# A change to a kernel

A Trainium2 kernel in raw Bass. Each change is traced through the code before it is run; then its result is given, and at the end why.

## The inputs

From the reference program:

~~~python
kernel_name = 'mk_gnn_resnorm_d4_gnn_r32_d0b686'
~~~

The reference program's inputs, by name, type and shape:

~~~text
x: float32 [3125, 256]
src: int32 [50000]
dst: int32 [50000]
edge_attr_3: float32 [50000, 3]
edge_weight: float32 [50000]
L0_gnn_weight: float32 [512, 256]
L0_gnn_bias: float32 [256]
L1_gnn_W: float32 [256, 256]
L1_gnn_a_src: float32 [8, 32]
L1_gnn_a_dst: float32 [8, 32]
L1_gnn_edge_W: float32 [256, 3]
L1_gnn_edge_b: float32 [256]
L1_gnn_bias: float32 [256]
L2_gnn_W_gcn: float32 [256, 64]
L2_gnn_b_gcn: float32 [64]
L2_gnn_g0: float32 [64]
L2_gnn_beta0: float32 [64]
L2_gnn_W1: float32 [64, 256]
L2_gnn_a_src1: float32 [4, 64]
L2_gnn_a_dst1: float32 [4, 64]
L2_gnn_b1: float32 [256]
L2_gnn_g1: float32 [256]
L2_gnn_beta1: float32 [256]
L2_gnn_W2: float32 [256, 256]
L2_gnn_a_src2: float32 [4, 64]
L2_gnn_a_dst2: float32 [4, 64]
L2_gnn_b2: float32 [256]
L2_gnn_g2: float32 [256]
L2_gnn_beta2: float32 [256]
L3_gnn_l0_w1: float32 [256, 256]
L3_gnn_l0_b1: float32 [256]
L3_gnn_l0_g1: float32 [256]
L3_gnn_l0_be1: float32 [256]
L3_gnn_l0_w2: float32 [256, 256]
L3_gnn_l0_b2: float32 [256]
L3_gnn_l0_g2: float32 [256]
L3_gnn_l0_be2: float32 [256]
L3_gnn_l1_w1: float32 [256, 256]
L3_gnn_l1_b1: float32 [256]
L3_gnn_l1_g1: float32 [256]
L3_gnn_l1_be1: float32 [256]
L3_gnn_l1_w2: float32 [256, 256]
L3_gnn_l1_b2: float32 [256]
L3_gnn_l1_g2: float32 [256]
L3_gnn_l1_be2: float32 [256]
L3_gnn_l2_w1: float32 [256, 256]
L3_gnn_l2_b1: float32 [256]
L3_gnn_l2_g1: float32 [256]
L3_gnn_l2_be1: float32 [256]
L3_gnn_l2_w2: float32 [256, 256]
L3_gnn_l2_b2: float32 [256]
~~~

## The kernel

This version passes the check below. Parts that the changes do not touch are left out, as marked.

~~~python
from contextlib import ExitStack
import concourse.bass as bass
from concourse import mybir
P = 128
N = 3125
NT = 25
NP = NT * P
E = 50000
ET = 392
EB, EQ = 4, 98
S = ET + NT - 1
SB, SQ = 4, 104
UN, HU = 16, 8
# ... lines 14 to 22 left out
HOLD, GRP = 8, 5
# ... lines 24 to 33 left out
GW = 272
# ... lines 35 to 38 left out
L0H = 4
QUADS = ET // L0H
FIRST = 12
WT = NT + 1
WCOLS = [2048, NP - 2048]
W_ZERO = 1280
QU = 4
# ... lines 46 to 55 left out
AX = mybir.AxisListType
# ... lines 57 to 61 left out
def build(nc, a):
    with ExitStack() as ctx:
# ... lines 64 to 69 left out
        shared_sb = sb("shared_sb", [P, 5 * HU * GW])
# ... lines 71 to 89 left out
        counts = sb("counts", [P, S], F16)
        carry_d = sb("carry_d", [EQ, NC])
        src_x = sb("src_x", [P, S], I32)
        src_xf, adj_xf, adj_f, w_xf, w_sum = [early_sb[:, j * S:(j + 1) * S] for j in range(5)]
# ... lines 94 to 96 left out
        lo_hot = sb("lo_hot", [P, UN // QU, P], BF16)
        not_lo = sb("not_lo", [P, QU, NT], BF16)
        lane_t = sb("lane_t", [P, 1])
        drel = sb("drel", [P, S])
# ... lines 101 to 104 left out
        with_first = sb("with_first", [SQ, SB, P])
        with_last = sb("with_last", [SQ, SB, P])
# ... lines 107 to 112 left out
        ident = sb("ident", [P, P])
        before = sb("before", [P, P])
        ones = sb("ones", [P, P])
# ... lines 116 to 137 left out
        apart = flat_p[:, 2176:2176 + 2 * QU * P].rearrange("p (h e) -> p h e", h=2)
# ... lines 139 to 141 left out
        flat_a = accum[:, :, :].rearrange("p t w -> p (t w)")
# ... lines 143 to 162 left out
        first_keys, last_keys = flat_o[0:8, 1024:1024 + S], flat_o[0:8, 1440:1440 + S]
# ... lines 164 to 169 left out
        neigh_t = flat_a[:, 0:NT * D].rearrange("p (t c n) -> p t c n", t=NT, c=DC)
        neigh_w = flat_a[:, 0:2 * NP].rearrange("p (c n) -> p c n", c=DC)
        w_ring = [resid_sb[:, 0:3 * WCOLS[0]].rearrange("p (r n) -> p r n", r=3),
                  score_sb[:, NT * GW:NT * GW + 3 * WCOLS[1]].rearrange("p (r n) -> p r n", r=3)]
# ... lines 174 to 181 stand in the diff
        def edge_rows(j):
            return flat_k[0:EQ, j * EB * P:(j + 1) * EB * P].rearrange("p (b e) -> p b e", b=EB)
        adj_d, adj_s, adj_c, adj_p, adj_n = [edge_rows(j).bitcast(I32) for j in range(5)]
        adj_row, adj_m, adj_t = edge_rows(5), edge_rows(6), edge_rows(7)
        prev_i = flat_k[0:EQ, 8 * EB * P:8 * EB * P + 1].bitcast(I32)
        prev_f = flat_k[0:EQ, 8 * EB * P + EB:8 * EB * P + EB + 1]
        carry_j = flat_k[0:EQ, 8 * EB * P + 2 * EB:8 * EB * P + 2 * EB + 1]
        carry_at = flat_k[0:EQ, 8 * EB * P + 3 * EB:8 * EB * P + 3 * EB + 1].bitcast(I32)
        weights_l1 = flat_k[:, 3456:3456 + 2 * GW].rearrange("p (c w) -> p c w", c=2)
# ... lines 191 to 199 stand in the diff
        ends_at = onehot[:, :, :].rearrange("p u w -> p (u w)").bitcast(BF16)[:, 0:2 * CW].rearrange("p (r w) -> p r w", r=2)
        peak_n = score_sb[:, NT * GW + S * 8:NT * GW + S * 8 + NT * 8].rearrange("p (t h) -> p t h", t=NT)
# ... lines 202 to 211 left out
        own_tmp = shared_sb[:, 0:GRP * D].rearrange("p (t h d) -> p t h d", t=GRP, h=4)
        sums_t = resid_sb[:, 0:2 * NP].rearrange("p (c n) -> p c n", c=2)
        crest_gcn = flat_pk[0:EQ, 2240:2240 + 64]
        h_gin = shared_sb[:, 0:NT * 3 * D // 2].bitcast(BF16).rearrange("p (t m d) -> p t m d", t=NT, m=3)
        c_gin = shared_sb[:, NT * 3 * D // 2:NT * 3 * D // 2 + 2 * EQ].rearrange("p (c w) -> p c w", c=2)
# ... lines 217 to 222 stand in the diff
        t_lo1 = dram("t_lo1", (S + UN, P), BF16)
        t_lo = dram("t_lo", ((S + UN) // QU, P, P), BF16)
# ... lines 225 to 243 left out
        w_ready = sem("w_ready")
        dv = sem("dv")
# ... lines 246 to 252 stand in the diff
            return [(n + end, c) for n, c in names]
        def by_layer(name, *counts):
            return [(f"{name}{k}", c) for k, c in enumerate(counts)]
        turns = [(n, NT) for n in ("x2", "gcnt", "gatt1", "gatt2", "l2r", "x3", "gint0", "gint1")]
        dense = ("gcn", "gin0", "gin1", "gin2")
        parts = [(f"{c}{n}", 1 if c else (5 if n == "gcn" else NT)) for n in dense for c in ("", "c")]
# ... lines 259 to 263 left out
        shared = [runs("_tp", *turns), runs("_ev", *turns), runs("_mm", *products), runs("_ev", *products),
# ... lines 265 to 268 left out
                  by_layer("segs_done", 4, 4, 4), by_layer("lrelu", 1, 1, 1), by_layer("alpha_sub", 2, 2, 2), by_layer("exp", 3, 2, 2),
                  by_layer("scores", 1, 1, 1), by_layer("ln", NG, NG, NC, NG), by_layer("gin_z", NC, NC, NC), by_layer("gin_h", NC, NC), by_layer("norm", NG, NG, NC, NG),
# ... lines 271 to 277 stand in the diff
                  [("ld_" + n, 16) for n in ("w0", "w1", "gcn")], [("ld_gat1", 80)], [("ld_gat2", 16)] + by_layer("ld_gin", 32, 32, 32),
# ... lines 279 to 285 left out
        def done(name):
            if name not in stage:
                stage[name] = (sem("s_" + name), 0)
            return stage[name][0]
        def count(name, n):
            return done(name), stage[name][1] + n
# ... lines 292 to 330 left out
        def _(sp):
            def put(dst, src, s, **how):
                sp.dma_start(dst, src, **how).then_inc(s, 16)
            put(te_last_i[:, :, :], a["dst2"].rearrange("(b q) e -> q b e", b=EB)[:, :, P - 1:P], done("ld_last"), allow_slow_non_contiguous=True)
            put(adj_d, a["dst2"].rearrange("(q b) e -> q b e", b=EB), done("ld_adj"))
# ... lines 336 to 341 stand in the diff
            put(t_key[0:ET, :].rearrange("(q b) e -> q b e", b=EB), adj_t, done("key_out"))
            put(t_key[ET:S, :], no_key, done("key_out"))
            sp.wait_ge(*count("keys", 1))
            put(t_drel.rearrange("(b q) e -> q b e", b=SB), drow_b, done("key_out"))
            sp.wait_ge(*count("keys", 2))
            put(t_hi.rearrange("(b q) e -> q b e", b=SB), hi_b, done("rows_out"))
            put(t_lo1[0:S, :].rearrange("(b q) e -> q b e", b=SB), lo_rows, done("rows_out"))
            put(t_lo1[S:S + UN, :], lo_rows[0:UN, 0, :], done("rows_out"))
            def on_each(t, first, n):
                return t[bass.ds(first, n), :].rearrange("s e -> (s e)").unsqueeze(0).to_broadcast([P, n * P])
# ... lines 352 to 362 stand in the diff
            for i in range(S // UN + 1):
# ... lines 364 to 368 left out
            for part in range(2):
                first = 0 if part == 0 else WCOLS[0]
                for t in range(WT):
# ... lines 372 to 374 left out
                    elif part == 0:
                        sp.wait_ge(*count("w_landed", QUADS))
                    if t >= 3:
                        sp.wait_ge(*count("w_used", part * NT + t - 2))
                    rows_t = P if t < NT else EQ
                    put(w_ring[part][0:rows_t, t % 3, :], w_rows[t * P:t * P + rows_t, first:first + WCOLS[part]], w_in[3 * part + t % 3])
            def score_rows(k):
# ... lines 382 to 385 left out
                def load_lo(i, h):
                    sp.wait_ge(*count("lo_hot", (2 * (S // UN) + 1) * k + 2 * i + h + 1))
                    sp.sem_inc(done("sp_go"), 1)
                    sp.dma_start(lo_w[:, h, :, :], t_lo[bass.ds(i * (UN // QU) + 2 * h, 2), :, :].rearrange("k p e -> p k e")).then_inc(lo_in[h], 16)
# ... lines 390 to 392 left out
                if k > 0:
                    def fetch_hot(i, q, first=False):
                        if not first:
                            sp.wait_ge(*count("dst_mm", S // QU * k + 8 * i + q - 5))
                        sp.sem_inc(done("sp_go"), 1)
                        sp.dma_start(hot_b[:, q, :, :].rearrange("p n e -> p (n e)"),
                                     t_hot[bass.ds(8 * i + q, 1), :, :].rearrange("a p e -> p (a e)")).then_inc(hot_in[q], 16)
# ... lines 400 to 410 left out
                def keep(i, q):
                    sp.wait_ge(*count("hot_k", 4 * i + q + 2))
                    sp.sem_inc(done("sp_go"), 1)
                    sp.dma_start(t_hot[bass.ds(4 * i + q, 1), :, :].rearrange("a p e -> p (a e)"),
                                 hot_k[:, q % 2, :, :].rearrange("p n e -> p (n e)")).then_inc(hot_kept[q % 2], 16)
                def fetch(i, q):
                    sp.wait_ge(*count("hot_s", 4 * i + q + 1))
                    sp.sem_inc(done("sp_go"), 1)
                    for j, t in enumerate((t_hi, t_drel)):
                        sp.dma_start(wide[:, q, j, :], on_each(t, i * UN + q * QU, QU)).then_inc(wide_in[q], 16)
                def fetch_attr(i, q):
                    sp.wait_ge(*count("attr_clear", 1))
                    sp.wait_ge(*count("enc_free", 4 * i + q + 1))
                    sp.sem_inc(done("sp_go"), 1)
# ... lines 425 to 469 left out
            sp.wait_ge(*count("diag_clear", 1))
# ... lines 471 to 493 left out
            for g in range(NG):
                first, last = GRP * g, min(GRP * g + GRP, whole)
# ... lines 496 to 500 left out
        def _(pool):
            pool.memset(prev_i, -1).then_inc(done("carry_set"), 1)
            pool.memset(flat_a[:, 6400:6400 + D], 0.0).then_inc(done("zeroed"), 1)
            pool.iota(iota[:, :], [[1, CW]], 0, 0, allow_small_or_imprecise_dtypes=True).then_inc(done("iota"), 1)
            pool.iota(iota_p[:, :], [[0, 1]], 0, 1, allow_small_or_imprecise_dtypes=True).then_inc(done("iota"), 1)
            pool.memset(ones[:, :], 1.0).then_inc(done("iota"), 1)
            pool.memset(flat_a[:, 5376:6400], 0.0).then_inc(done("zeroed"), 1)
            pool.wait_ge(*count("te", 1))
            for to, source, landing in ((key_i, a["dst2"], "key_rows"), (srow_i, a["src2"], "src_rows"), (attr_g, a["attr"], "attr_rows")):
                for b in range(SB):
                    pool.indirect_dma_start(to[:, b, :], None, source, bass.IndirectOffsetOnAxis(ap=te_i[:, b:b + 1], axis=0)).then_inc(done(landing), 16)
            pool.sem_inc(done("hot_s"), UN // QU)
            pool.wait_ge(*count("carry_at", 1))
            pool.indirect_dma_start(x_carry, None, a["x_pad"], bass.IndirectOffsetOnAxis(ap=carry_at, axis=0)).then_inc(done("x_carry"), 16)
# ... lines 515 to 521 stand in the diff
                                            None).then_inc((moved + gath)[n % (2 * NACC)], 16)
                    if n >= 2 * NACC and quads_by[n - 2 * NACC] > quads_by[n - 2 * NACC - 1]:
                        pool.sem_inc(done("w_landed"), quads_by[n - 2 * NACC] - quads_by[n - 2 * NACC - 1])
                for n in range(EDGES_T - 2 * NACC, EDGES_T):
                    pool.wait_ge(*written(0, n))
                pool.sem_inc(done("w_landed"), QUADS - quads_by[EDGES_T - 2 * NACC - 1])
            weight_sums()
            def adjacency():
                pool.wait_ge(*count("adj_zero", 16 * CLEAR * NG))
                pool.wait_ge(*count("counts", 1))
# ... lines 532 to 536 left out
            def carry_ends(name, ready):
                pool.wait_ge(*ready)
                for i, n in enumerate(SEQ):
                    if i >= 2:
                        pool.wait_ge(*count("agg_mm_" + name, i - 1))
                    pool.sem_inc(done("pool_go"), 1)
                    pool.tensor_scalar(ends_at[0:EQ, i % 2, :], iota[0:EQ, :], carry_d[:, n:n + 1], None, ALU.is_equal).then_inc(done("ends_" + name), 1)
            def gathers(g, tab, w, ready, n):
                def four(i, c, first=False):
# ... lines 546 to 549 left out
                    pool.sem_inc(done("pool_go"), 1)
# ... lines 551 to 554 left out
                def into(i, h, first=False):
                    pool.wait_ge(idx_ready, (S // HU) * g + (RS // HU) * i + h + 1)
                    pool.sem_inc(done("pool_go"), 1)
                    four(i, 2 * h, first)
                    four(i, 2 * h + 1, first)
                def looked_up():
                    for h in range(2):
                        pool.wait_ge(hot_kept[h], 16 * (S // QU // 2) + 16)
                    pool.wait_ge(*count("sc_dv", 2 + S // QU))
# ... lines 564 to 574 left out
            def gathers_x():
                pool.wait_ge(*count("table1", 16))
                pool.wait_ge(*count("kept", 32))
                for n in range(S // HU):
                    if n >= RG[1] // HU:
                        pool.wait_ge(msg_ready, S + HU * n - RG[1] + HU)
                    for c in (2 * n, 2 * n + 1):
                        if c >= 2:
                            pool.wait_ge(*landed(1, 0, c - 2))
                        pool.sem_inc(done("pool_go"), 1)
                        for u in range(c % 2 * GU, c % 2 * GU + GU):
                            pool.indirect_dma_start(x_rows[n % (RG[1] // HU)][:, u, :], None, table[1],
                                                    bass.IndirectOffsetOnAxis(ap=src_x[:, n * HU + u:n * HU + u + 1], axis=0)).then_inc(gath[c % NACC], 16)
# ... lines 588 to 590 left out
            pool.memset(early_sb[:, :].rearrange("p (u w) -> p u w", w=GW)[:, :, D + 8:D + 9], 1.0).then_inc(done("early_one"), 1)
# ... lines 592 to 595 left out
            for l in range(3):
                carry_ends(f"gin{l}", (step_mm, RS + 3 * S) if l == 0 else count(f"agg_mm_gin{l - 1}", NC))
        @block.tensor
        def _(pe):
            pe.sem_inc(step_mm, RS)
            pe.sem_inc(done("enc_free"), 4)
            pe.sem_inc(done("src_mm"), 2)
            pe.sem_inc(done("dst_mm"), 2)
            tn_regs = [pe.alloc_register(f"pe_tn{u}") for u in range(UN)]
            def turn(name, f_in, src, bank, ready, tiles=range(NT)):
                for t in tiles:
# ... lines 607 to 613 left out
            pe.wait_ge(*count("step_mask", EB))
# ... lines 615 to 619 left out
            mm.then_inc(done("te_ps"), 1)
            for b in range(EB):
                mm = pe.matmul(ps[:, 0, 0:S], ones[0:EQ, :], mask_t[:, b, :], start=(b == 0), stop=(b == EB - 1))
            mm.then_inc(done("te_ps"), 1)
            for b in range(EB):
                mm = pe.matmul(ps[:, 3, 404:404 + NT], ones[0:EQ, :], tiles_le[:, b, :], start=(b == 0), stop=(b == EB - 1))
            mm.then_inc(done("te_ps"), 1)
            pe.wait_ge(*count("adj_rows", 1))
            for b in range(EB):
# ... lines 629 to 646 stand in the diff
                    if t == NT:
                        pe.wait_ge(*count("x_carry", 16))
                    for n, (bank, col, first, w) in enumerate(w_banks[part]):
                        if part == 1 and t == 0:
# ... lines 651 to 655 left out
                        rows_t = P if t < NT else EQ
                        lhs = hrows[:, t, f * P:(f + 1) * P] if t < NT else x_carry[:, f * P:(f + 1) * P]
                        mm = pe.matmul(ps[:, bank, col:col + w], lhs, w_ring[part][0:rows_t, t % 3, first:first + w], start=(t == 0 and col == 0), stop=(t == NT and (part, n) != (1, 2)))
                        if t == NT:
                            mm.then_inc(done("w_out"), 1)
# ... lines 661 to 666 stand in the diff
                n = product_at[kind, t]
                if n < 3:
# ... lines 669 to 999 left out
        def _(act):
            act.sem_inc(done("enc_done"), 2)
            act.sem_inc(done("hot_k"), 1)
            for h in range(2):
                act.sem_inc(hot_kept[h], 16)
            act.wait_ge(*count("zeroed", 2))
# ... lines 1006 to 1037 stand in the diff
            act.dma_start(weights[:, :, 0:D], a["L0_gnn_weight"].rearrange("(c p) n -> p c n", p=P)).then_inc(done("ld_w0"), 16)
            with act.Fori(FIRST // 2, FIRST // 2 + CLEAR * NG // 2) as i:
                for h in range(2):
                    act.dma_start(cells[bass.ds(2 * (i - FIRST // 2) + h, 1), :, :].rearrange("k p w -> p (k w)"), nothing).then_inc(done("adj_zero"), 16)
                    compare(i, h)
# ... lines 1043 to 1046 left out
            def turned(name, p, c, dst, bank=0, tiles=range(NT)):
                for t in tiles:
                    act.wait_ge(*count(name + "_tp", t + 1))
                    act.activation(dst[0:p, 0:c, t * P:(t + 1) * P], ps[0:p, bank + t % 4, 0:c * P].rearrange("p (c n) -> p c n", c=c),
                                   ACT.Copy).then_inc(done(name + "_ev"), 1)
# ... lines 1052 to 1055 left out
            def rows_out(name, w, scale=None, tiles=range(NT)):
                for t in tiles:
                    act.wait_ge(*count(name + "_mm", t + 1))
                    act.activation(hrows[:, t, 0:w], ps[:, 4 + t % 4, 0:w], ACT.Copy,
                                   scale=1.0 if scale is None else scale(t)).then_inc(done(name + "_ev"), 1)
            def encoded():
                with act.Fori(0, S // UN) as i:
                    for q in range(UN // QU):
# ... lines 1064 to 1068 left out
                        act.activation(apart[:, :, :], wide[:, q, :, :], ACT.Abs, bias=iota_m[:, :]).then_inc(done("apart"), 1)
                        act.wait_ge(*count("apart", n + 1))
                        act.wait_ge(hot_kept[q % 2], 8 * (4 * i + q - q % 2) + 16)
                        act.activation(hot_k[:, q % 2, :, :], apart[:, :, :], ACT.Relu, bias=ones[:, 0:1], scale=-1.0).then_inc(done("hot_k"), 1)
                        act.activation(hot_t[:, q % 2, :], apart[:, 1, :], ACT.Relu, bias=ones[:, 0:1], scale=-1.0).then_inc(done("hot_s"), 1)
                        act.wait_ge(*count("dst_used", 4 * i + q + 1))
                        act.wait_ge(*count("enc_free", 4 * i + q + 5))
                        act.activation(enc[:, q * QU:q * QU + QU, :], ps[:, 2:4, :].rearrange("p b (j d) -> p (b j) d", j=2),
                                       ACT.Relu).then_inc(done("enc_done"), 1)
            def index(g, i, h):
                at = place(g, i, h)
                act.activation(idx_a[:, at * HU:at * HU + HU], src_x[:, bass.ds(i * RS + h * HU, HU)], ACT.Copy).then_inc(idx_ready, 1)
            def first_indices(g):
                if g == 1:
                    act.sem_inc(idx_ready, S // HU)
# ... lines 1084 to 1088 left out
            def one_hot(g, i, h):
# ... lines 1090 to 1093 left out
                last.then_inc(done("gaps"), 1)
                act.wait_ge(*count("gaps", turn + 1))
                act.activation(onehot[:, pair, :], onehot[:, pair, :], ACT.Relu, bias=ones[:, 0:1], scale=-1.0).then_inc(oh_ready, 1)
            def edge_weights(g, i, h):
# ... lines 1098 to 1100 left out
                act.activation(around[g][place(g, i, h)][:, :, D:D + 8], alpha[:, now, :], ACT.Copy).then_inc(w_ready, 1)
# ... lines 1102 to 1161 left out
            def split(name, n, src, p0, rest, p1, ready, ahead=None):
                for t in range(n + 1):
                    if ahead is not None:
                        ahead(t)
                    if t < n:
                        act.wait_ge(*ready(t))
                        act.activation(p0(t), src(t), ACT.Copy).then_inc(done("p0_" + name), 1)
                    if t > 0:
                        act.wait_ge(*count("rest_" + name, t))
                        act.activation(p1(t - 1), rest(t - 1), ACT.Copy).then_inc(done("p1_" + name), 1)
            def first_layer_nodes():
# ... lines 1173 to 1181 left out
                def rows_of(g):
                    for t in range(GRP * g, GRP * g + GRP):
                        n = product_at["l1", t]
                        act.wait_ge(*count("node_mm", n + 1))
                        act.activation(hrows[:, t, 0:GW], ps[:, product_bank(n), 0:GW], ACT.Copy).then_inc(done("l1_ev"), 1)
# ... lines 1187 to 1193 stand in the diff
                    act.activation(neigh_w[:, 0, first:first + w], ps[:, bank, col:col + w], ACT.Copy).then_inc(done("w_ev_act"), 1)
                rooted(0)
# ... lines 1196 to 1199 left out
                for n in range(2):
                    bank, col, first, w = w_banks[1][n]
                    act.wait_ge(*count("w_out", 8 + n + 1))
                    act.activation(neigh_w[:, 0, WCOLS[0] + first:WCOLS[0] + first + w], ps[:, bank, col:col + w], ACT.Copy).then_inc(done("w_ev_act"), 1)
# ... lines 1204 to 1230 left out
            act.memzero(weights[:, 1, 0:D]).then_inc(done("diag_clear"), 1)
# ... lines 1232 to 1244 left out
            for g in range(NG):
                if g + 1 < NG:
                    rooted_five(g + 1)
                for t in tiles_of(g):
                    act.wait_ge(*count("x2_tp", t + 1))
                    act.activation(neigh_t[:, t, :, :], ps[:, t % 4, 0:D].rearrange("p (c n) -> p c n", c=DC), ACT.Copy).then_inc(done("x2_ev"), 1)
# ... lines 1251 to 1261 left out
            for j in range(NC + 1):
                if j < NC:
                    n0, w = NODE_CHUNKS[j]
                    act.activation(cols[0:64, 0, n0:n0 + w], cols[0:64, 0, n0:n0 + w], ACT.Identity, bias=bnsc[0:64, 0, 1:2],
                                   scale=bnsc[0:64, 0, 0:1]).then_inc(done("gat_in1"), 1)
# ... lines 1267 to 1326 left out
            def biased(name, dst, bias):
                n = 0
                for n0, w in NODE_CHUNKS:
                    for m in range(DC):
                        act.wait_ge(*count(name, n + 1))
                        act.activation(dst[:, m, n0:n0 + w], ps[:, 4 + n % 4, 0:w], ACT.Identity,
                                       bias=vec(bias, m)).then_inc(done(name + "_ev"), 1)
# ... lines 1334 to 1340 left out
            for l in range(3):
# ... lines 1342 to 1351 left out
                act.activation(c_gin[:, :, :], ps[:, 0:2, P:LAST_W], ACT.Copy).then_inc(done(f"carry_ev_gin{l}"), 1)
# ... lines 1353 to 1370 left out
        def _(dve):
            chain = [0]
            def link(ins):
                chain[0] += 1
# ... lines 1375 to 1381 stand in the diff
            dve.wait_ge(*count("iota", 3))
# ... lines 1383 to 1388 left out
            for b in range(EB):
                link(dve.tensor_scalar(te_last[:, b:b + 1], te_last[:, b:b + 1], iota_p[0:EQ, :], float(EQ * b + 1), ALU.add, ALU.add))
                dve.tensor_scalar(mask_t[:, b, :], iota[0:EQ, 0:S], te_last[:, b:b + 1], None, ALU.is_ge).then_inc(done("step_mask"), 1)
# ... lines 1392 to 1405 left out
            dve.wait_ge(*count("te_ps", 1))
            dve.tensor_copy(te_i[:, :], ps[0:SQ, 1, 0:SB]).then_inc(done("te"), 1)
# ... lines 1408 to 1410 left out
            dve.wait_ge(*count("te_ps", 2))
# ... lines 1412 to 1430 left out
            dve.scalar_tensor_tensor(adj_t, adj_n, float(P * AROW - CW), adj_row, ALU.mult, ALU.add).then_inc(done("adj_rows"), 1)
# ... lines 1432 to 1434 left out
            dve.wait_ge(*count("adj_tp", 1))
# ... lines 1436 to 1438 left out
            dve.tensor_scalar(need_i[:, :], need_f, float(QUADS), None, ALU.min).then_inc(done("need"), 1)
            by_quad = ps[:, 7, 0:ET].rearrange("p (b q) -> p q b", b=EB)
            dve.tensor_copy(w_x[:, 0:ET].rearrange("p (q b) -> p q b", b=EB), ps[:, 3, 0:ET].rearrange("p (b q) -> p q b", b=EB))
# ... lines 1442 to 1447 stand in the diff
            link(dve.tensor_copy(srow, srow_i))
            for b in range(SB):
                link(dve.tensor_scalar(drow[:, b, :], key[:, b, :], pre4[0:SQ, b:b + 1], None, ALU.add))
            dve.tensor_copy(drow_b, drow).then_inc(done("keys"), 1)
# ... lines 1452 to 1456 left out
            dve.tensor_copy(lo_rows, lo_rows_i).then_inc(done("keys"), 1)
            def barrier_of(out):
                link(dve.tensor_scalar(out, out, 1.0, BIG, ALU.subtract, ALU.mult))
            dve.wait_ge(*count("steps_ps", 1))
            dve.tensor_copy(src_xf[:, 0:S], ps[:, 2, 0:S]).then_inc(done("pre"), 1)
            dve.wait_ge(*count("pre", 1))
            def run_starts():
                link(dve.tensor_copy(src_x[:, :], src_xf[:, 0:S]))
                link(dve.memset(reset_f[:, :, 0:1], -BIG))
                link(dve.tensor_tensor(reset_f[:, :, 1:P], key[:, :, 1:P], key[:, :, 0:P - 1], ALU.is_equal))
                barrier_of(reset_f[:, :, 1:P])
            def run_ends():
                link(dve.memset(reset_r[:, :, P - 1:P], -BIG))
                link(dve.tensor_copy(reset_r[:, :, 0:P - 1], reset_f[:, :, 1:P]))
            def step_edge(same, at):
                for b in range(SB):
# ... lines 1473 to 1479 stand in the diff
            def through():
                link(dve.tensor_tensor(through_f[:, :], carry_ok[:, 0:S], last_keys, ALU.mult))
                link(dve.tensor_tensor(through_r[:, :], carry_ok[:, 1:S + 1], last_keys, ALU.mult))
                barrier_of(carry_ok[:, :])
                barrier_of(through_f[:, :])
                barrier_of(through_r[:, :])
            def weight_parts():
                dve.wait_ge(*count("ld_attrw", 16))
                link(dve.tensor_copy(attr_wb[:, :], attr_w[:, :]))
                link(dve.tensor_tensor(attr_w[:, :], attr_w[:, :], attr_wb[:, :], ALU.subtract))
                dve.tensor_copy(attr_wb[32:64, :], attr_w[32:64, :])
                link(dve.tensor_copy(attr_wb[64:AK, :], attr_w[64:AK, :]))
                link(dve.tensor_tensor(attr_w[64:AK, :], attr_w[64:AK, :], attr_wb[64:AK, :], ALU.subtract))
                link(dve.tensor_copy(attr_wb[64:AK, :], attr_w[64:AK, :]))
            def attr_part(m):
# ... lines 1495 to 1542 stand in the diff
                    last = dve.bn_stats(stats[:, t, 0:6], resid[:, t, :])
                link(last)
# ... lines 1545 to 1549 left out
            def centred(k, n, now):
# ... lines 1551 to 1553 left out
                dve.scalar_tensor_tensor(small[:, at, 3], mv[:, at, 0], -1.0, small[:, at, 2], ALU.mult, ALU.mult).then_inc(done(f"ln{k}"), 1)
# ... lines 1555 to 1570 left out
            def node_scores(k, H, name):
                dve.wait_ge(*count(name, NT))
                if H == 8:
# ... lines 1574 to 1579 left out
                    dve.tensor_tensor(src_b8[:, 2, :], src_r8, src_b8[:, 1, :], ALU.subtract).then_inc(done(f"scores{k}"), 1)
                else:
# ... lines 1582 to 1591 left out
                    dve.tensor_tensor(dst_b[:, :, 2, :], dst_r, dst_b[:, :, 1, :], ALU.subtract).then_inc(done(f"scores{k}"), 1)
            def edge_scores(k, H):
                def lo_compare(i, h):
                    dve.wait_ge(lo_in[h], 16 * ((S // UN + 1 - h) * k + i + 1))
                    dve.wait_ge(*count("src_mm", 4 * (S // UN) * k + 4 * i + 2 * h))
                    dve.tensor_scalar(lo_hot[:, 2 * h:2 * h + 2, :], lo_w[:, h, :, :], lane_t[:, :], None, ALU.is_equal).then_inc(done("lo_hot"), 1)
                def of_nodes(i, q):
# ... lines 1599 to 1601 left out
                    dve.tensor_reduce(alpha[:, now, 0:4], ps[:, q % 2, 0:QU * NT * H].rearrange("p (u h t) -> p u h t", u=QU, h=H),
                                      AX.X, ALU.max).then_inc(done("src_used"), 1)
# ... lines 1604 to 1608 left out
                    dve.tensor_tensor(alpha[:, now, 0:4], alpha[:, now, 0:4], peak[:, now, 0:4], ALU.add).then_inc(done("sc_dv"), 1)
                def of_edges(i, q):
# ... lines 1611 to 1621 left out
                    last = dve.tensor_tensor(by_head[:, :, :, 0:32], enc[:, q * QU:q * QU + QU, :].rearrange("p u (h d) -> p u h d", h=8),
# ... lines 1623 to 1626 left out
                    dve.tensor_reduce(alpha[:, now, :], by_head, AX.X, ALU.add).then_inc(done("sc_dv"), 1)
# ... lines 1628 to 1790 left out
            def first_layer_nodes():
                def evicted(n, part):
                    bank, col, first, w = w_banks[part][n]
# ... lines 1794 to 1968 left out
def kernel(**inputs):
# ... lines 1970 to 1974 left out
    def tiles(x, fill, n):
# ... lines 1976 to 1981 left out
    arrays["ew2"] = tiles(v["edge_weight"], 0, ET)
# ... lines 1983 to 2010 left out
~~~

## The check

Each version is built for the chip and then run in the instruction-level simulator with its race detector on. The run must end, and the outputs must be finite and agree with the reference within bounds. A version can fail by a data race, a semaphore race, a deadlock, NaN or inf, wrong values, a read of memory that it has not written, or a refusal by the build. The simulator fills memory that was never written with NaN and refuses most reads of bytes that still belong to an earlier tile.

## Change 1, to the kernel above

~~~diff
--- before.py
+++ after.py
@@ -174,8 +174,9 @@
         w_banks = [[(4 * f + v, 0, v * 512, 512) for f in range(DC) for v in range(4)],
                    [at for f in range(DC) for at in ((2 * f, 0, 0, 512), (2 * f + 1, 0, 512, 512), (4, f * P, 1024, P))]]
         x_carry = shared_sb[0:EQ, 1024:1024 + D]
-        wide_w = shared_sb[:, 0:2 * L0H * P].rearrange("p (h e) -> p h e", h=2)
-        w_eq = flat_a[:, 2048:4096].rearrange("p (u e) -> p u e", u=L0H)
+        ew_q = shared_sb[0:EQ, 0:EB * P].rearrange("p (b e) -> p b e", b=EB)
+        values = flat_a[:, 2048:2832].bitcast(BF16).rearrange("p (j v) -> p j v", v=4)
+        same_key = [buf.bitcast(BF16).rearrange("p (u e) -> p u e", u=L0H) for buf in (shared_sb[:, 3200:4224], flat_a[:, 2880:3904])]
         tiles_le = flat_a[0:EQ, 4096:4096 + EB * NT].rearrange("p (b t) -> p b t", b=EB)
         flat_k = score_sb[:, NT * GW:NT * GW + 2 * S * 8]
         attr_b = flat_k[0:SQ, 0:SB * 6 * P].bitcast(BF16).rearrange("p (b m e) -> p b m e", b=SB, m=3)
@@ -191,9 +192,7 @@
         no_key = flat_k[0:S - ET, 9 * EB * P:9 * EB * P + P]
         lo_rows = flat_k[0:SQ, 5216:5472].bitcast(BF16).rearrange("p (b e) -> p b e", b=SB)
         lo_rows_i = flat_k[0:SQ, 5472:5984].rearrange("p (b e) -> p b e", b=SB).bitcast(I32)
-        counted_f = flat_k[:, 4800:4800 + S]
         wide_key = shared_sb[:, 2176:2176 + 2 * L0H * P].rearrange("p (h e) -> p h e", h=2)
-        key_eq = shared_sb[:, 3200:3200 + L0H * L0H * P // 2].bitcast(BF16).rearrange("p (u e) -> p u e", u=L0H)
         key_gap = flat_a[:, 4224:4224 + 2 * L0H * P].rearrange("p (u e) -> p u e", u=2)
         ring = {"gcn": shared_sb[:, 0:HOLD * GRP * CW // 2].bitcast(F16).rearrange("p (r c w) -> p r c w", r=HOLD, c=GRP),
                 "gin": score_sb[:, 0:HOLD * GRP * CW // 2].bitcast(F16).rearrange("p (r c w) -> p r c w", r=HOLD, c=GRP)}
@@ -217,6 +216,10 @@
         cb_gin = score_sb[0:EQ, 10240:10240 + 3 * D // 2].bitcast(BF16).rearrange("p (m d) -> p m d", m=3)
         rest_gin = score_sb[:, 11776:11776 + 4 * D].rearrange("p (r d) -> p r d", r=4)
         ps = ctx.enter_context(nc.psum_tensor("ps", [P, 8, 512], F32))
+        ps_flat = ps[:, :, :].rearrange("p b c -> p (b c)")
+        BANK_Q = 512 // (4 * L0H)
+        SUMS_AT = 4 * 512
+        sums_of = lambda n: (min(BANK_Q * n, QUADS), min(BANK_Q * n + BANK_Q, QUADS))
         table = [dram(f"table{k}", (NP, DX if k == 1 else D)) for k in range(3)]
         t_adj = dram("t_adj", (ACELLS, 1), F16)
         t_key = dram("t_key", (S, P))
@@ -246,7 +249,7 @@
         moved = [sem(f"moved{k}") for k in range(NACC)]
         attr_in = [sem(f"attr_in{h}") for h in range(2)]
         key_in = [sem(f"key_in{h}") for h in range(2)]
-        in_four, so_far = attr_in + key_in, [0, 0, 16 * QUADS, 16 * QUADS]
+        in_four, so_far = attr_in + key_in, [0, 0, 16 * (QUADS // 2), 16 * (QUADS // 2)]
         adj_in = [sem(f"adj_in{r}") for r in range(HOLD)]
         adj_used = sem("adj_used")
         def runs(end, *names):
@@ -271,7 +274,7 @@
                   [(f"elu_neg{k}", NC) for k in (1, 2)], [(f"elu_exp{k}", NC) for k in (1, 2)], [(f"elu_x{k}", NC) for k in (1, 2)],
                   [(f"elu_bias{k}", 1) for k in (1, 2)],
                   [(f"{n}{k}", c) for k in (1, 2) for n, c in (("gat_in", NC), ("self_sub", 1), ("gat_out", NG))] + [("elu2", NC)],
-                  [("weighted1", 2), ("self_w1", 1), ("weighted2", 2), ("self_w2", 1)], [("diag_clear", 1), ("apart", S // QU), ("gaps", 3 * (S // HU))], [("x1_back", 16), ("x2_back", 16)], [("step_mask", EB), ("te", 1), ("adj_rows", 1), ("adj_ev", 1), ("keys", 2), ("pre", 1), ("attr_split", 1)], [("te_ps", 3), ("adj_tp", 1), ("steps_ps", 2), ("steps_ev", 3), ("early_one", 1)],
+                  [("weighted1", 2), ("self_w1", 1), ("weighted2", 2), ("self_w2", 1)], [("diag_clear", 1), ("apart", S // QU), ("gaps", 3 * (S // HU))], [("x1_back", 16), ("x2_back", 16)], [("step_mask", EB), ("te", 1), ("adj_rows", 1), ("adj_ev", 1), ("keys", 2), ("pre", 1), ("attr_split", 1)], [("te_ps", 3), ("adj_tp", 1), ("steps_ps", 2), ("steps_ev", 1), ("early_one", 1)],
                   [("p0_" + n, c) for n, c in parts], [("rest_" + n, c) for n, c in parts],
                   [("p1_" + n, c) for n, c in parts], [("split_" + n, c) for n, c in parts],
                   [("carry_ev_" + n, 1) for n in dense], [("carry_tp_" + n, 1) for n in dense[1:]],
@@ -336,6 +339,7 @@
             put(adj_s, a["src2"].rearrange("(q b) e -> q b e", b=EB), done("ld_adj"))
             sp.wait_ge(*count("carry_set", 1))
             put(prev_i[1:EQ, :], a["dst2"].rearrange("(q b) e -> q b e", b=EB)[0:EQ - 1, EB - 1, P - 1:P], done("ld_adj"), allow_slow_non_contiguous=True)
+            put(ew_q, a["ew2"].rearrange("(q b) e -> q b e", b=EB), done("ld_ew"))
             put(attr_w[:, :], a["attr_w"], done("ld_attrw"))
             put(hrows[:, :, 0:D], a["x_pad"].rearrange("(t p) d -> p t d", p=P), done("ld_xh"))
             sp.wait_ge(*count("adj_rows", 1))
@@ -352,11 +356,10 @@
             sp.wait_ge(*count("key_out", 48))
             with sp.Fori(0, QUADS // 2) as i:
                 for h in range(2):
-                    sp.wait_ge(*count("counted", 2 * i + h + 1))
+                    sp.wait_ge(*count("same_dve", 2 * i + h + 1))
                     sp.wait_ge(*count("key_used", 2 * i + h + 1))
                     sp.sem_inc(done("sp_go"), 1)
                     sp.dma_start(wide_key[:, h, :], on_each(t_key, i * 2 * L0H + h * L0H, L0H)).then_inc(key_in[h], 16)
-                    sp.dma_start(wide_w[:, h, :], on_each(a["ew2"], i * 2 * L0H + h * L0H, L0H)).then_inc(key_in[h], 16)
             put(weights_l1[:, :, 0:D], a["L1_gnn_W"].rearrange("(c p) n -> p c n", p=P), done("ld_w1"))
             sp.wait_ge(*count("rows_out", 48))
             by_steps = t_lo.rearrange("n (j r) e -> (n j) r e", j=QU)
@@ -515,7 +518,7 @@
             def weight_sums():
                 pool.wait_ge(*count("w_zero", 16 * (WT // 2)))
                 for n, j in enumerate(w_order):
-                    pool.wait_ge(*count("counted", j // L0H + 3))
+                    pool.wait_ge(*count("w_summed", j // L0H // BANK_Q + 1))
                     if n >= 2 * NACC:
                         pool.wait_ge(*written(0, n - 2 * NACC))
                     pool.indirect_dma_start(t_w, bass.IndirectOffsetOnAxis(ap=w_x[:, j:j + 1], axis=0), w_sum[:, j:j + 1],
@@ -629,18 +632,23 @@
                 pe.transpose(ps[:, 3, b * EQ:(b + 1) * EQ], adj_m[:, b, :], ident[0:EQ, 0:EQ])
                 mm = pe.transpose(ps[:, 7, b * EQ:(b + 1) * EQ], adj_t[:, b, :], ident[0:EQ, 0:EQ])
             mm.then_inc(done("adj_tp"), 1)
+            pe.wait_ge(*count("ld_ew", 16))
+            for b in range(EB):
+                mm = pe.transpose(ps[:, 6, b * EQ:(b + 1) * EQ], ew_q[:, b, :], ident[0:EQ, 0:EQ])
+            mm.then_inc(done("ew_tp"), 1)
             pe.wait_ge(*count("keys", 1))
             for n, t in ((2, srow), (4, drow)):
                 for b in range(SB):
                     mm = pe.transpose(ps[:, n, b * SQ:(b + 1) * SQ], t[:, b, :], ident[0:SQ, 0:SQ])
             mm.then_inc(done("steps_ps"), 1)
             pe.wait_ge(*count("keys", 2))
+            pe.wait_ge(*count("values", 1))
             for n in range(2):
                 for b in range(SB):
                     mm = pe.matmul(ps[0:8, 5 + n, b * SQ:(b + 1) * SQ], edge_keys[:, n, b, :], ident[0:SQ, 0:SQ], start=True, stop=True)
             mm.then_inc(done("steps_ps"), 1)
             pe.wait_ge(*count("pre", 1))
-            pe.wait_ge(*count("steps_ev", 3))
+            pe.wait_ge(*count("steps_ev", 1))
             def weighted_rows(part, between=lambda t: None):
                 for t in range(WT):
                     pe.wait_ge(w_in[3 * part + t % 3], 16 * (t // 3 + 1))
@@ -661,6 +669,20 @@
                     if t < NT:
                         mm.then_inc(done("w_used"), 1)
                     between(t)
+            pe.sem_inc(done("quad_sum"), 2)
+            pe.wait_ge(*count("adj_ev", 1))
+            with pe.Fori(0, QUADS // 2) as i:
+                for h in range(2):
+                    k = 2 * i + h
+                    pe.wait_ge(*count("same_dve", k + 3))
+                    pe.wait_ge(*count("same_act", k + 1))
+                    for u in range(L0H):
+                        out = ps_flat[:, bass.ds(SUMS_AT + 4 * L0H * k + 4 * u, 4)]
+                        for b in range(L0H):
+                            mm = pe.matmul(out, same_key[h][:, b, u * P:(u + 1) * P], values[:, bass.ds(L0H * k + b, 1), :].rearrange("p j v -> p (j v)"),
+                                           start=(b == 0), stop=(b == L0H - 1))
+                    mm.then_inc(done("quad_sum"), 1)
+            pe.wait_ge(*count("w_summed", 4))
             pe.wait_ge(*count("ld_xh", 16))
             weighted_rows(0)
             def product(kind, t, parts):
@@ -1006,32 +1028,19 @@
             no_sums = flat_a[:, 5376:5376 + W_ZERO].unsqueeze(1).to_broadcast([P, 2 * NP // W_ZERO, W_ZERO])
             for part in t_w.rearrange("(k p n w) o -> k p n (w o)", k=WT // 2, p=P, w=W_ZERO):
                 act.dma_start(part, no_sums).then_inc(done("w_zero"), 16)
-            act.wait_ge(*count("steps_ps", 2))
-            act.activation(drel[:, :], ps[:, 4, 0:S], ACT.Copy).then_inc(done("steps_ev"), 1)
-            act.activation(first_keys, ps[0:8, 5, 0:S], ACT.Copy).then_inc(done("steps_ev"), 1)
-            act.activation(last_keys, ps[0:8, 6, 0:S], ACT.Copy).then_inc(done("steps_ev"), 1)
             def compare(i, h):
                 k = 2 * i + h
-                act.wait_ge(key_in[h], 32 * i + 32)
-                act.wait_ge(*count("key_eq", k + 1))
-                at = [bass.ds(i * 2 * L0H + h * L0H + 2 + u, 1) for u in range(2)]
-                for u in range(2):
-                    last = act.activation(key_gap[:, u, :], wide_key[:, h, :], ACT.Abs, bias=adj_f[:, at[u]], scale=-1.0)
-                last.then_inc(done("key_used"), 1)
+                act.wait_ge(key_in[h], 16 * i + 16)
+                act.activation(key_gap[:, h, :], wide_key[:, h, :], ACT.Abs, bias=adj_f[:, bass.ds(k * L0H + L0H - 1, 1)], scale=-1.0).then_inc(done("key_used"), 1)
                 act.wait_ge(*count("key_used", k + 3))
-                for u in range(2):
-                    last = act.activation(key_eq[:, 2 + u, :], key_gap[:, u, :], ACT.Relu, bias=ones[:, 0:1], scale=-1.0, accum_out=counted_f[:, at[u]])
-                last.then_inc(done("key_eq"), 1)
-            act.sem_inc(done("key_eq"), 1)
-            act.sem_inc(done("key_used"), 2)
+                act.wait_ge(*count("quad_sum", k + 1))
+                act.activation(same_key[h][:, L0H - 1, :], key_gap[:, h, :], ACT.Relu, bias=ones[:, 0:1], scale=-1.0).then_inc(done("same_act"), 1)
+            act.sem_inc(done("key_used"), FIRST + 2)
+            act.sem_inc(done("same_act"), FIRST)
             nothing = flat_a[0:P // 2, 5376:5376 + GRP * CW // 2].bitcast(F16)
             cells = t_adj.rearrange("(k p w) o -> k p (w o)", k=CLEAR * NG, p=P // 2)
+            act.wait_ge(*count("attr_split", 1))
             act.wait_ge(*count("adj_ev", 1))
-            with act.Fori(0, FIRST // 2) as i:
-                for h in range(2):
-                    compare(i, h)
-            act.wait_ge(*count("attr_split", 1))
-            act.wait_ge(*count("steps_ev", 3))
             act.dma_start(t_attr.rearrange("(b q) e -> q b e", b=SB), attr_b.rearrange("p b m e -> p b (m e)")).then_inc(done("attr_out"), 16)
             act.dma_start(rows[:, :, :], a["rows"]).then_inc(done("ld_rows"), 16)
             act.dma_start(vecs[:, :, :], a["vecs"]).then_inc(done("ld_vecs"), 16)
@@ -1187,7 +1196,6 @@
                 normal = lambda g: normalise(0, g + 1, range(GRP * g, GRP * g + GRP))
                 act.wait_ge(*count("key_out", 48))
                 act.wait_ge(*count("rows_out", 48))
-                act.wait_ge(*count("counted", QUADS + 2))
                 for n in range(4):
                     bank, col, first, w = w_banks[0][n]
                     act.wait_ge(*count("w_out", n + 1))
@@ -1375,7 +1383,7 @@
                 ins.then_inc(dv, 1)
                 dve.wait_ge(dv, chain[0])
             dve.sem_inc(step_acc, len(RING))
-            for name, n in (("src_used", 2), ("dst_used", 2), ("counted", 2), ("lo_hot", 2), ("sc_dv", 2)):
+            for name, n in (("src_used", 2), ("dst_used", 2), ("same_dve", 2), ("lo_hot", 2), ("sc_dv", 2)):
                 dve.sem_inc(done(name), n)
             tn_regs = [dve.alloc_register(f"tn{u}") for u in range(HU)]
             pre4 = flat_a[:, 4200:4204]
@@ -1442,6 +1450,16 @@
             dve.tensor_copy(adj_x[:, 0:ET], ps[:, 7, 0:ET])
             dve.tensor_copy(adj_f[:, 0:ET].rearrange("p (q b) -> p q b", b=EB), by_quad).then_inc(done("adj_ev"), 1)
             dve.wait_ge(*count("adj_ev", 1))
+            ew_t = ps[:, 6, 0:ET].rearrange("p (b q) -> p q b", b=EB)
+            rest = w_sum[:, 0:ET].rearrange("p (q b) -> p q b", b=EB)
+            parts = [values[:, :, v].rearrange("p (q b) -> p q b", b=EB) for v in range(4)]
+            dve.memset(values[:, :, 0:1], 1.0)
+            dve.wait_ge(*count("ew_tp", 1))
+            link(dve.tensor_copy(parts[1], ew_t))
+            link(dve.tensor_tensor(rest, ew_t, parts[1], ALU.subtract))
+            link(dve.tensor_copy(parts[2], rest))
+            dve.tensor_tensor(parts[3], rest, parts[2], ALU.subtract).then_inc(done("values"), 1)
+            dve.wait_ge(*count("values", 1))
             dve.wait_ge(*count("key_rows", 16 * SB))
             dve.wait_ge(*count("src_rows", 16 * SB))
             link(dve.tensor_copy(key, key_i))
@@ -1473,7 +1491,11 @@
                     link(dve.tensor_scalar(same[:, b, :], key[:, b, :], key[:, b, at], None, ALU.is_equal))
                 barrier_of(same[:, :, :])
             def carries():
-                dve.wait_ge(*count("steps_ev", 3))
+                dve.wait_ge(*count("steps_ps", 2))
+                dve.tensor_copy(drel[:, :], ps[:, 4, 0:S])
+                dve.tensor_copy(first_keys, ps[0:8, 5, 0:S])
+                dve.tensor_copy(last_keys, ps[0:8, 6, 0:S]).then_inc(done("steps_ev"), 1)
+                dve.wait_ge(*count("steps_ev", 1))
                 link(dve.memset(carry_ok[:, :], 0.0))
                 link(dve.tensor_tensor(carry_ok[:, 1:S], first_keys[:, 1:S], last_keys[:, 0:S - 1], ALU.is_equal))
                 link(dve.tensor_tensor(last_keys, first_keys, last_keys, ALU.is_equal))
@@ -1495,48 +1517,36 @@
                 link(dve.tensor_copy(attr_b[:, :, m, :], attr_g))
             def attr_rest(m):
                 link(dve.tensor_tensor(attr_g, attr_g, attr_b[:, :, m, :], ALU.subtract))
-            def compare(i, h):
+            def compare(i, h, tiles=L0H - 1):
                 k = 2 * i + h
-                dve.wait_ge(key_in[h], 32 * i + 32)
-                dve.wait_ge(*count("counted", k + 2))
-                for u in range(L0H):
-                    at = bass.ds(k * L0H + u, 1)
-                    dve.scalar_tensor_tensor(w_eq[:, u, :], wide_key[:, h, :], adj_f[:, at], wide_w[:, h, :], ALU.is_equal, ALU.mult, accum_out=w_sum[:, at])
-                for u in range(2):
-                    at = bass.ds(k * L0H + u, 1)
-                    last = dve.tensor_scalar(key_eq[:, u, :], wide_key[:, h, :], adj_f[:, at], 0.0, ALU.is_equal, ALU.add, accum_out=counted_f[:, at])
-                last.then_inc(done("counted"), 1)
-            compare(0, 0)
-            compare(0, 1)
-            run_starts()
-            compare(1, 0)
-            run_ends()
-            step_edge(with_first, slice(0, 1))
-            compare(1, 1)
-            step_edge(with_last, slice(P - 1, P))
-            compare(2, 0)
-            carries()
-            compare(2, 1)
-            through()
-            compare(3, 0)
-            weight_parts()
-            dve.wait_ge(*count("attr_rows", 16 * SB))
-            compare(3, 1)
-            attr_part(0)
-            compare(4, 0)
-            attr_rest(0)
-            compare(4, 1)
-            attr_part(1)
-            compare(5, 0)
-            attr_rest(1)
-            compare(5, 1)
+                dve.wait_ge(key_in[h], 16 * i + 16)
+                dve.wait_ge(*count("quad_sum", k + 1))
+                for u in range(tiles):
+                    last = dve.tensor_scalar(same_key[h][:, u, :], wide_key[:, h, :], adj_f[:, bass.ds(k * L0H + u, 1)], None, ALU.is_equal)
+                last.then_inc(done("same_dve"), 1)
+            def bank_of_sums(n):
+                first, last = sums_of(n)
+                dve.wait_ge(*count("quad_sum", last + 2))
+                out = ps_flat[:, SUMS_AT + 4 * L0H * first:SUMS_AT + 4 * L0H * last].rearrange("p (j v) -> p j v", v=4)
+                dve.tensor_reduce(w_sum[:, L0H * first:L0H * last], out[:, :, 1:4], AX.X, ALU.add)
+                dve.tensor_copy(counts[:, 0:ET].rearrange("p (b q) -> p q b", b=EB)[:, first:last, :],
+                                out[:, :, 0].rearrange("p (q b) -> p q b", b=EB)).then_inc(done("w_summed"), 1)
+            for k, work in enumerate(((carries,), (through,), (run_starts,), (run_ends,), (lambda: step_edge(with_first, slice(0, 1)),), (lambda: step_edge(with_last, slice(P - 1, P)),),
+                                      (weight_parts,), (lambda: attr_part(0),), (lambda: attr_rest(0),), (lambda: attr_part(1),), (lambda: attr_rest(1),), ())):
+                compare(k // 2, k % 2, L0H)
+                if k == 7:
+                    dve.wait_ge(*count("attr_rows", 16 * SB))
+                for part in work:
+                    part()
             dve.tensor_copy(attr_b[:, :, 2, :], attr_g).then_inc(done("attr_split"), 1)
-            with dve.Fori(FIRST // 2, QUADS // 2) as i:
-                for h in range(2):
-                    compare(i, h)
-            dve.wait_ge(*count("counted", QUADS + 2))
-            dve.wait_ge(*count("key_eq", QUADS + 1))
-            dve.tensor_copy(counts[:, 0:ET].rearrange("p (b q) -> p b q", b=EB), counted_f[:, 0:ET].rearrange("p (q b) -> p b q", b=EB)).then_inc(done("counts"), 1)
+            for n, (first, last) in enumerate(((FIRST // 2, BANK_Q // 2 + 1), (BANK_Q // 2 + 1, BANK_Q + 1), (BANK_Q + 1, QUADS // 2))):
+                with dve.Fori(first, last) as i:
+                    for h in range(2):
+                        compare(i, h)
+                bank_of_sums(n)
+            bank_of_sums(3)
+            dve.wait_ge(*count("w_summed", 4))
+            dve.sem_inc(done("counts"), 1)
             all_rows = lambda v, w=D: v.unsqueeze(1).to_broadcast([P, NT, w])
             def spread(k, now):
                 for t in now:
~~~

### Trace

1. The hunks, in order.
- Views: `wide_w` and `w_eq` go. `ew_q` (shared_sb 0:512), `values` (flat_a 2048:2832) and two `same_key` buffers (shared_sb 3200:4224, flat_a 2880:3904) come in. `counted_f` and `key_eq` go.
- PSUM: `ps_flat`, `BANK_Q`, `SUMS_AT`, `sums_of`.
- `so_far` for key_in becomes 16 * 49. The `steps_ev` stage count goes from 3 to 1.
- SP: an `ew_q` load. The key loop waits on `same_dve` and no longer loads weights.
- Pool: waits on `w_summed` instead of `counted`.
- PE: transposes of `ew_q` into bank 6, a `values` wait, `steps_ev` 1, then a loop of matmuls into banks 4 to 7 with `quad_sum`, and a `w_summed` wait.
- ACT: the three `steps_ps` copies go. `compare` makes one tile per quad, starting at quad 12. A late `counted` wait goes.
- - DVE: the seed is renamed, `values` is built, `carries` takes over the three PSUM copies, `compare` and the main loop are rewritten, and `bank_of_sums` is added.

2. Sizes. `values` needs 392 * 4 = 1568 bf16, which is 784 words; 2048 + 784 = 2832. Each `same_key` is 4 * 512 bf16 = 1024 words; 3200 + 1024 = 4224 and 2880 + 1024 = 3904. In shared_sb, `wide_key` ends at 2176 + 1024 = 3200, so it only abuts. In flat_a, `key_gap` begins at 4224 and `tiles_le` at 4096. The new views do not overlap each other or these.

3. PSUM addressing. BANK_Q = 512 / 16 = 32. Quad k starts at 2048 + 16k: quad 0 opens bank 4, quad 31 ends at 2560, quad 32 opens bank 5, quad 64 bank 6, and quads 96 and 97 lie at the start of bank 7. Each output is 4 columns inside one bank. `start=(b == 0)` clears the bits of the whole bank. The Trainium skill's PSUM page says that this clears bits and not data, and the groups here are finished one after another, so completed sums survive. Operands are bf16 with K = 128; output is F32. Legal.

4. Does the bank 6 transpose of weights collide with `last_keys`? DVE reads `ps[:, 6, 0:ET]` for `parts[1]` and `rest`, then increments `values`. PE has `pe.wait_ge(*count("values", 1))` before the matmuls to banks 5 and 6. That closes it. `ew_tp` gates the DVE read, and `ld_ew` gates the transpose.

5. Loads of keys. `same_dve` is seeded with 2, so SP trips k = 0 and 1 pass `same_dve >= k + 1`, and k = 2 needs 3, which is DVE compare 0. `key_used` is seeded with FIRST + 2 = 14, so SP waits k + 1 = 1 to 14 pass for quads 0 to 13, which replace buffers that ACT has not read. Quad 14 needs 15, which is the first ACT Abs at k = 12. One DMA per trip gives key_in 16 * (i + 1), matching `16 * i + 16`, with 49 per half matching `so_far`.

6. The PE quad loop. For quad 0 it waits `same_dve >= 3` (seed 2 plus compare 0) and `same_act >= 1` (seed FIRST = 12 covers quads 0 to 11). Quad 12 needs `same_act` 13, which is ACT's first compare. Quad 97 needs `same_dve` 100, which is 2 + 98. The counts are consistent.

7. The reuse of `same_key[h]`. DVE and ACT both wait `quad_sum >= k + 1`. With a seed of 2, quads 0 and 1 may write, and quad 2 needs 3, which is PE's quad 0. This depends on the seed being issued before the first compare. Where is it issued? On PE, program order is:
`pe.wait_ge(*count("pre", 1))`
`pe.wait_ge(*count("steps_ev", 1))`
`def weighted_rows(...)` (defines only, issues nothing)
`pe.sem_inc(done("quad_sum"), 2)`
So the seed comes only after the `steps_ev` wait has passed.

8. Who increments `steps_ev`? ACT's three increments are removed. The remaining one is in `carries`: `dve.tensor_copy(last_keys, ps[0:8, 6, 0:S]).then_inc(done("steps_ev"), 1)`. When does DVE issue it? The loop is `for k, work in enumerate(((carries,), (through,), ...` with body `compare(k // 2, k % 2, L0H)` first and `part()` afterwards. At k = 0, `compare(0, 0, 4)` runs before `carries`.

9. Compare 0 on DVE: `dve.wait_ge(key_in[h], 16 * i + 16)` is 16, then `dve.wait_ge(*count("quad_sum", k + 1))` is 1. `quad_sum` has only two incrementers: the seed of step 7 and `mm.then_inc(done("quad_sum"), 1)` in the PE loop after it. Both follow PE's `steps_ev` wait. `quad_sum` is a new name in none of the changed stage lists, so `done` gives it a semaphore of its own at base 0, and the wait needs a value of 1.

10. The cycle: DVE waits for `quad_sum` 1, which PE posts after `steps_ev`; PE waits for `steps_ev`, which DVE posts in `carries` after compare 0. Can another increment meet PE's wait? The list `("te_ps", 3), ("adj_tp", 1), ("steps_ps", 2), ("steps_ev", 1), ("early_one", 1)` suggests one semaphore with cumulative bases, so the wait would be for 7, with 6 reached by `steps_ps`. Only `early_one` could supply the seventh out of turn. It stands on Pool after `weight_sums()`, whose first index waits for `w_summed`, itself posted by DVE after its main loop. So Pool cannot break the cycle.

11. Could ACT or SP supply anything? ACT seeds only `key_used` and `same_act`, and its `compare` also waits for `quad_sum`. SP supplies only DMA completions. Each engine's stream is in order, so neither PE nor DVE can pass its wait. No data, timing or schedule changes this.

12. Remaining places. `bank_of_sums(0)` waits 34, which means quads 0 to 31 summed, and the preceding loop reaches quad 33 (i = 16), so bank 4 is complete while PE writes bank 5. The loops cover i = 6 to 16, 17 to 32 and 33 to 48. The final call waits 100. `counts` follows `w_summed` 4. Pool's `j // L0H // BANK_Q + 1` names the bank of its index. These close, but none of them is passed.

13. Weighing. The circular wait between `steps_ev` and `quad_sum` occurs on every schedule at the first DVE compare, before any summation. The work ahead of it (weight transposes, `values`, step transposes) is gated by waits, and no earlier fault was found in the printed lines. The forecast is a deadlock: DVE at `quad_sum` 1, PE at `steps_ev` 1, and Pool, ACT and SP stalled behind them.

Verdict before the run: it deadlocks (chance of passing: 3 in 100).

### Result

The version deadlocked.

~~~text
DeadlockException: Deadlock detected!
simulate(): machine quiescent with 15 timeline(s) still parked — deadlock:
  Core 0: DVE waits for PE, PE waits for PL, PL waits for DVE.
  The program has branches, so an instruction said to be still to come may never run.
  Core 0: DVE is stuck at I-24207 (TensorScalarPtr, kernel.py:1525): s_quad_sum (Sem236) is 0 and must be >= 1. PE I-8568 (EventSemaphore,
~~~

## Trying a fix

Step 10 found it. DVE stands in `compare(0, 0, L0H)` with `s_quad_sum` 0, needing 1. The cut message's wait of PE on Pool fits `steps_ev`, whose semaphore step 10 shares with `early_one`. The misplaced line is the seed `pe.sem_inc(done("quad_sum"), 2)`, which must precede that wait.

~~~diff
--- before.py
+++ after.py
@@ -604,4 +604,5 @@
             pe.sem_inc(done("enc_free"), 4)
             pe.sem_inc(done("src_mm"), 2)
+            pe.sem_inc(done("quad_sum"), 2)
             pe.sem_inc(done("dst_mm"), 2)
             tn_regs = [pe.alloc_register(f"pe_tn{u}") for u in range(UN)]
@@ -670,5 +671,4 @@
                         mm.then_inc(done("w_used"), 1)
                     between(t)
-            pe.sem_inc(done("quad_sum"), 2)
             pe.wait_ge(*count("adj_ev", 1))
             with pe.Fori(0, QUADS // 2) as i:
~~~

With the seed among the first PE instructions, compare 0 passes, `carries` posts `steps_ev`, and PE enters the quad loop. Compare 2 then needs `quad_sum` 3, which quad 0 supplies. All totals stay, ending at 100. The remaining risk is what the deadlock hid: the new views against left-out users of `flat_a` and `shared_sb`, the later ACT loop in left-out lines, and the precision of the three bf16 parts. The printed counts close, so a pass is likelier. Chance of passing: 77 in 100.

The patched version passed the check.

The run confirms the moved seed: the deadlock is gone and nothing hidden behind it fails the check; the patched version was not run on a chip. The patch cures the fault and gives up no overlap or part of the change. Neither hunk was tested alone. "must precede that wait" is too strong: with the seed left in place, calling `carries` before compare 0 would also open the cycle.

## Why change 1 failed

The rule comes from the code: an in-order stream cannot post what stands behind its own wait. Before the change, ACT posted `steps_ev` behind its `steps_ps` wait, and DVE's compares waited on `counted`, which DVE seeded itself at its head, so no compare waited on a count that PE posts. The Trainium skill's hang page lists unsatisfiable semaphore waits as a cause of hangs, so a chip would hang too (not run).

The trace in hindsight. The forecast was right, and steps 7 to 10 decided it. Step 11 is false in "ACT seeds only `key_used` and `same_act`": ACT also does `act.sem_inc` on `enc_done`, `hot_k`, `hot_kept` and `idx_ready`. It is also false in "SP supplies only DMA completions": SP does `sp.sem_inc(done("sp_go"), 1)`. None of these feeds `quad_sum` or `steps_ev`, so the cycle stands. Step 10 is imprecise in "posted by DVE after its main loop": `bank_of_sums` posts `w_summed` after each of the three loops and once more at the end, but every one of these posts lies behind compare 0.

The message settles step 9's claim of a base of 0. Step 10's value 7 rests on the left-out sharing code, though the Pool link fits it. The patched version settles that the remaining counts meet the check.

To carry over. When a change adds an increment or moves one to another engine, walk that engine's stream up to it and check that no earlier wait there needs, directly or through other engines, something the waiting engine posts only afterwards; a seed that marks buffers as free at the start must stand ahead of such a wait.
